# A change to a kernel

A Trainium2 kernel in raw Bass. Each change is traced through the code before it is run; then its result is given, and at the end why.

## The inputs

From the reference program:

~~~python
kernel_name = 'mk_prb_d1_jaxref_r8_0b5f7f'
~~~

The reference program's inputs, by name, type and shape:

~~~text
L0_attn_x: float32 [16, 256, 128]
L0_attn_Wqkv: float32 [128, 384]
L0_attn_bqkv: float32 [384]
L0_attn_Wout: float32 [128, 128]
L0_attn_bout: float32 [128]
L0_attn_omega: float32 [2, 16, 8, 32]
L0_attn_quad_nodes: float32 [2]
L0_attn_quad_weights: float32 [2]
L0_ffn_gamma_x: float32 [128]
L0_ffn_gamma_slot: float32 [128]
L0_ffn_slot_embeds: float32 [8, 64, 128]
L0_ffn_w1: float32 [128, 512]
L0_ffn_w2: float32 [512, 128]
~~~

## The kernel

This version passes the check below. Parts that the changes do not touch are left out, as marked.

~~~python
from contextlib import ExitStack
import concourse.bass as bass
from concourse import mybir
F32 = mybir.dt.float32
F32R = mybir.dt.float32r
F16 = mybir.dt.float16
BF16 = mybir.dt.bfloat16
ALU = mybir.AluOpType
ACT = mybir.ActivationFunctionType
AX_X = mybir.AxisListType.X
B, T, C = 16, 256, 128
HEADS, HD = 16, 8
R, M = 2, 32
GROUPS = HEADS // 4
QUADS = 4
TILES = T // 128
SLOTS = 512
NCH = SLOTS // 128
HID = 512
MCH = HID // 128
LN_EPS = 1e-5
NORM_FLOOR = 1e-24
VAR_FLOOR = NORM_FLOOR * LN_EPS / C
DEN_FLOOR = 1e-6
CLIP = 20.0
LOWEST = -3.0e38
BLOCKS = ((0, 0, 0, T, 0), (64, 64, 64, T, 64), (128, 0, 128, 192, 256), (192, 64, 128, T, 256))
LN_EXP = "natural_log_exp_and_others"
GELU = "gelu_and_others"
SQRT = "sqrt_and_others"
def count(b, per, extra):
    i, u = b
    if isinstance(i, int):
        return (2 * i + u) * per + extra
    return i * (2 * per) + (u * per + extra)
def landed(b, extra):
    i, u = b
    return i * 32 + 32 * extra
def after(eng, sem, value):
    if isinstance(value, int) and value <= 0:
        return
    eng.wait_ge(sem, value)
def hold(eng, sem, value):
    if isinstance(value, int) and value <= 0:
        return
    eng.wait_ge(sem, value)
    eng.nop(nofuse=True)
def v_col(a):
    return (HD + 1) * (a % 2)
def step(b, k):
    i, u = b
    u += k
    return (i + u // 2, u % 2)
def is_row(b, r):
    i, u = b
    return isinstance(i, int) and 2 * i + u == r
def run_rows(eng, row):
    for u in range(2):
        row((0, u), u == 0, True, True)
    with eng.Fori(1, B // 2 - 1) as i:
        for u in range(2):
            row((i, u), False, True, True)
    for u in range(2):
        row((B // 2 - 1, u), False, u == 0, False)
def build(nc, x, Wqkv, bqkv, Wout, bout, omega, nodes, weights, gamma_x, gamma_slot, slot_embeds,
          w1, w2, out):
    with ExitStack() as ctx:
        def sb(name, shape, dt=F32):
            return ctx.enter_context(nc.sbuf_tensor(name, shape, dt))
        def pb(name, shape):
            return ctx.enter_context(nc.psum_tensor(name, shape, F32))
        def sem(name):
            return ctx.enter_context(nc.semaphore(name))
# ... lines 74 to 98 left out
        om_scale = sb("om_scale", [128, R])
# ... lines 100 to 105 left out
        omega_f = sb("omega_f", [128, GROUPS, 128])
        omega_st = sb("omega_st", [128, GROUPS, 128], F16)
        omega_lo = sb("omega_lo", [128, GROUPS, 128], F16)
# ... lines 109 to 151 left out
        d_om = sem("d_om")
        d_dup = sem("d_dup")
# ... lines 154 to 160 left out
        d_bo = sem("d_bo")
# ... lines 162 to 170 left out
        f_root = sem("f_root")
# ... lines 172 to 174 left out
        om_s = sem("om_s")
# ... lines 176 to 205 left out
        st_zero = sem("st_zero")
# ... lines 207 to 238 left out
        slt_ok = sem("slt_ok")
        slh_ok = sem("slh_ok")
        sll_ok = sem("sll_ok")
        hd_ok = sem("hd_ok")
        ge_ok = sem("ge_ok")
        pr_ok = sem("pr_ok")
        prs_ok = sem("prs_ok")
        fi_ok = sem("fi_ok")
        rf_ok = sem("rf_ok")
        o1_ok = sem("o1_ok")
        o2_ok = sem("o2_ok")
        VE, VL, VY, VT, SG, NQ, NM, NL, NY, NT, CS, CT_ = range(12)
        def stacked(a):
            return stack[:, :, :, :, :, a, :].rearrange("p j k g u d -> p (j k g u) d")
        def parted():
            return qk_n[:, :, :].rearrange("p j (h d) -> p (j h) d", d=16)
        def home(b, g):
            if is_row(b, B - 1):
                return (x01, p_s)[g][:, :, 384:512]
            if g == 1:
                return x01[:, 1, 0:256].rearrange("p (j t) -> p j t", j=TILES)
            return p_s[:, :, 384:512]
        def heads_out(b):
            return p_t if is_row(b, B - 1) else x23
        def load_omega(eng):
            for u in range(2):
                for h in range(2):
                    row = 64 * u + HD * h
                    for r in range(R):
                        col = 64 * h + 32 * r
                        eng.dma_start(omega_f[row:row + HD, :, col:col + 32],
                                      omega[r].rearrange("(g q) d m -> q d g m", q=4)[2 * u + h]).then_inc(d_om, 16)
        def squares(eng, b):
            hold(eng, qkvs_ok, count(b, 1, 1))
            eng.tensor_tensor(qk_sq[:, :, :], qkv[:, :, 0:256], qkv[:, :, 0:256], ALU.mult).then_inc(sq_ok, 1)
        def qk_apply(eng, b):
            hold(eng, qk_nw, count(b, 3, 3))
            rn = small[:, NT, :].rearrange("p (j h a) -> p j h a", j=2, a=1).broadcast_to([128, 2, 32, HD])
            eng.tensor_tensor(qk_n[:, :, :].rearrange("p j (h d) -> p j h d", d=HD),
                              qkv[:, :, 0:256].rearrange("p j (h d) -> p j h d", d=HD), rn,
                              ALU.mult).then_inc(qkn_ok, 1)
        def stack_low(eng, b):
            hold(eng, sthi_ok, count(b, 1, 1))
            hold(eng, d_st, count(b, 16, 0))
            hold(eng, qkn_ok, count(b, 1, 1))
            eng.tensor_tensor(stacked(1), parted(), stacked(0), ALU.subtract).then_inc(stlo_ok, 1)
        block = ctx.enter_context(nc.Block())
        @block.sync
        def _(sp):
            def load_x(b, off):
                hold(sp, xg_ok, count(b, 1, -1))
                hold(sp, xr_ok, count(b, 1, -1))
                v = x[bass.ds(off, T), :].rearrange("(a p) c -> p a c", p=64)
                sp.dma_start(xin[0:64, b[1], :, :], v[:, 0:4:3, :]).then_inc(d_x[b[1]], 16)
                sp.dma_start(xin[64:128, b[1], :, :], v[:, 1:3, :]).then_inc(d_x[b[1]], 16)
            def store(b, off):
                hold(sp, o2_ok, count(b, 1, 1))
                v = out[bass.ds(off, T), :].rearrange("(a p) c -> p a c", p=64)
                sp.dma_start(v[:, 0:4:3, :], out_sb[0:64, b[1], :, :]).then_inc(d_out[b[1]], 16)
                sp.dma_start(v[:, 1:3, :], out_sb[64:128, b[1], :, :]).then_inc(d_out[b[1]], 16)
            def turn_stack(b):
                hold(sp, sthi_ok, count(b, 1, 1))
                hold(sp, stlo_ok, count(b, 1, 1))
                hold(sp, stcp_ok, count(b, 1, 1))
                hold(sp, ft_ok, count(b, 4, -4))
                hold(sp, fg_ok, count(b, 4, -4))
                sp.dma_start_transpose(stack_t[:, b[1], :, :, :, :].rearrange("p j k g t -> p (j k g) t"),
                                       stack[:, :, :, :, :, :, :].rearrange("p j k g u a d -> p (j k g u a d)")
                                       ).then_inc(d_st, 16)
            def place(b, k):
                i, u = b
                if isinstance(i, int):
                    return (2 * i + u + k) * T
                return sp.snap(i * (2 * T) + (u + k) * T)
            def spread(dst, src, n):
                return sp.dma_start(dst[:, :], src.rearrange("(a n) -> a n", a=1).broadcast_to([dst.shape[0], n]))
            first = x[0:T, :].rearrange("(a p) c -> p a c", p=64)
            sp.dma_start(xin[0:64, 0, :, :], first[:, 0:4:3, :]).then_inc(d_x[0], 16)
            for h in range(2):
                sp.dma_start(se_rows[:, 2 * h:2 * h + 2, :], slot_embeds[256 * h:256 * h + 256, :].rearrange(
                    "(c p) d -> p c d", p=128)).then_inc(d_se[h], 16)
            for dst, src in ((gx_col, gamma_x), (gs_col, gamma_slot)):
                sp.dma_start(dst[:, :], src.rearrange("(a n) -> a n", n=1)).then_inc(d_gs, 16)
            sp.wait_ge(om_zero, 1)
            load_omega(sp)
            load_x((0, 1), T)
            spread(bout_bc, bout, C).then_inc(d_bo, 16)
            sp.dma_start(w1_f[:, :], w1).then_inc(d_w1, 16)
            sp.dma_start(w2_sb[:, :, :], w2.rearrange("(c p) d -> p c d", p=128)).then_inc(d_late, 16)
            sp.dma_start(wout_sb[:, :], Wout).then_inc(d_late, 16)
            sp.wait_ge(om_s, 3)
            for u in range(2):
                o = 64 * u
                sp.dma_start(omega_st[o + 16:o + 32, :, :], omega_st[o:o + 16, :, :]).then_inc(d_dup, 16)
                sp.dma_start(omega_st[o + 32:o + 48, :, :], omega_lo[o:o + 16, :, :]).then_inc(d_dup, 16)
            sp.wait_ge(st_zero, 1)
            turn_stack((0, 0))
            def row(b, first, nxt, nxt2):
                if nxt2:
                    load_x(step(b, 2), place(b, 2))
                if not first:
                    turn_stack(b)
                if not first and not is_row(b, 1):
                    store(step(b, -2), place(b, -2))
            run_rows(sp, row)
            store((B // 2 - 1, 0), (B - 2) * T)
            sp.wait_ge(o2_ok, B)
            v = out[(B - 1) * T:B * T, :].rearrange("(a p) c -> p a c", p=64)
            sp.dma_start(v[:, 0:4:3, :], out_sb[0:64, 1, :, :]).then_inc(d_out[1], 16)
            for u in range(2):
                sp.wait_ge(d_out[u], 16 * B)
        LATE = 2
        @block.gpsimd
        def _(pool):
            pool.memset(ident[:, :], 1.0).then_inc(pool_id, 1)
            pool.wait_ge(pool_id, 1)
            pool.affine_select(out=ident[:, :], in_=ident[:, :], compare_op=ALU.is_equal, fill=0.0, base=0,
                               pattern=[[-1, 128]], channel_multiplier=1).then_inc(pool_id, 1)
            for dst, src, got in ((weight_c, weights, d_wt), (node_c, nodes, d_col)):
                for h in range(2):
                    pool.dma_start(dst[64 * h:64 * h + 64, :],
                                   src.rearrange("(r m n) -> r m n", m=1, n=1).broadcast_to([R, M, 1])
                                   ).then_inc(got, 16)
            pool.memset(stack[:, :, :, :, :, 3, :].rearrange("p j k g u d -> p (j k g u) d"), 0.0).then_inc(st_zero, 1)
            pool.memset(causal[:, :], 1.0).then_inc(pool_id, 1)
            pool.wait_ge(pool_id, 3)
            for o in (0, 256):
                last = pool.affine_select(out=causal[:, o:o + 128], in_=causal[:, o:o + 128], compare_op=ALU.is_ge,
                                          fill=0.0, base=0, pattern=[[1, 128]], channel_multiplier=-1)
            last.then_inc(pool_id, 1)
            pool.wait_ge(pool_id, 4)
            pool.memset(causal[0:64, 320:384], 0.0).then_inc(pool_id, 1)
            pool.memset(causal[64:128, 256:320], 1.0).then_inc(pool_id, 1)
            pool.wait_ge(pool_id, 6)
            pool.tensor_scalar(neg_ident[:, :], ident[:, :], -1.0, None, ALU.mult).then_inc(pool_id, 1)
            pool.memset(xg[:, :, :, C:C + 1], 1.0)
            pool.memset(proc[:, :, C:C + 1], 1.0)
            pool.wait_ge(vz_const, 1)
            for a in range(4):
                one = v_col(a) + HD
                last = pool.memset(vw[:, :, :, QUADS * a:QUADS * a + QUADS, one:one + 1], 1.0)
            last.then_inc(vz_const, 1)
            pool.wait_ge(vz_const, 2)
            def residual(b):
                hold(pool, d_x[b[1]], landed(b, 1))
                hold(pool, o1_ok, count(b, 1, -1))
                pool.tensor_tensor(xres[:, b[1], :, :], xin[:, b[1], :, :],
                                   bout_bc[:, :].rearrange("p (a c) -> p a c", a=1).broadcast_to([128, TILES, C]),
                                   ALU.add).then_inc(xr_ok, 1)
            def place_v(b):
                hold(pool, qkvs_ok, count(b, 1, 1))
                hold(pool, cx_ok, count(b, 4, -4))
                for a in range(4):
                    heads = slice(QUADS * a, QUADS * a + QUADS)
                    c = 256 + 32 * a
                    last = pool.tensor_copy(vw[:, b[1], :, heads, v_col(a):v_col(a) + HD],
                                            qkv[:, :, c:c + 32].rearrange("p j (h d) -> p j h d", d=HD))
                last.then_inc(v_ok, 1)
            def mask_pair(b, p):
                hold(pool, ev_ok, count(b, 2, p - 5))
                v = s_sb[:, p, :, :].rearrange("p k (a t) -> p k a t", t=128)[:, :, 0:3:2, :]
                m = causal[:, :].rearrange("p (k a t) -> p k a t", k=1, t=128)[:, :, 0:3:2, :].broadcast_to(
                    [128, 2, 2, 128])
                pool.tensor_tensor(v, v, m, ALU.mult).then_inc(mb_ok, 1)
            def mask_b(b, p):
                hold(pool, eb_ok, count(b, 6, p + 1))
                v = s_sb[:, p, 1, :].rearrange("p (a t) -> p a t", t=128)[:, 0:3:2, :]
                m = causal[:, :].rearrange("p (a t) -> p a t", t=128)[:, 0:3:2, :]
                pool.tensor_tensor(v, v, m, ALU.mult).then_inc(mb_ok, 1)
            pool.wait_ge(d_om, 16 * 8)
            pool.wait_ge(f_root, 1)
            for r in range(R):
                v = omega_f[:, :, :].rearrange("p g (h r m) -> p (g h) r m", h=2, r=R)[:, :, r, :]
                last = pool.tensor_scalar(v, v, om_scale[:, r:r + 1], None, ALU.mult)
            last.then_inc(om_s, 1)
            pool.wait_ge(om_s, 1)
            pool.tensor_copy(omega_st[:, :, :], omega_f[:, :, :]).then_inc(om_s, 1)
            pool.wait_ge(om_s, 2)
            pool.tensor_tensor(omega_lo[:, :, :], omega_f[:, :, :], omega_st[:, :, :], ALU.subtract).then_inc(om_s, 1)
            pool.wait_ge(d_bo, 16)
            residual((0, 0))
            place_v((0, 0))
            pool.wait_ge(w1_s, 2)
            pool.tensor_tensor(w1_lo[:, :], w1_f[:, :], w1_hi[:, :].bitcast(F32), ALU.subtract).then_inc(w1_split, 1)
            def first_row():
                b, b1 = (0, 0), (0, 1)
                residual(b1)
                squares(pool, b1)
                mask_b(b, 0)
                mask_b(b, 1)
                place_v(b1)
                mask_b(b, 2)
                mask_b(b, 3)
                qk_apply(pool, b1)
                hold(pool, qkn_ok, count(b1, 1, 1))
                hold(pool, d_st, count(b1, 16, 0))
                pool.tensor_copy(stacked(2), parted()).then_inc(stcp_ok, 1)
                stack_low(pool, b1)
                mask_b(b, 4)
                mask_b(b, 5)
            def row(b, first, nxt, nxt2):
                b1, bp = step(b, 1), step(b, -1)
                if first:
                    first_row()
                    return
                mask_pair(bp, 6)
                mask_pair(bp, 7)
                if nxt:
                    residual(b1)
                    squares(pool, b1)
                mask_b(b, 0)
                mask_b(b, 1)
                if nxt:
                    qk_apply(pool, b1)
                    stack_low(pool, b1)
                mask_b(b, 2)
                mask_b(b, 3)
                if nxt:
                    place_v(b1)
                mask_b(b, 4)
                mask_b(b, 5)
# ... lines 460 to 462 left out
            m = causal[:, :].rearrange("p (a t) -> p a t", t=128)[:, 0:3:2, :]
            pool.tensor_tensor(v, v, m, ALU.mult).then_inc(mb_ok, 1)
        @block.scalar
        def _(act):
            def ln_exp(src, log, y, w, done, got):
                nc.scalar.activation(small[:, log, 0:w], small[:, src, 0:w], ACT.Ln).then_inc(done, 1)
                after(act, done, got)
                nc.scalar.activation(small[:, y, 0:w], small[:, log, 0:w], ACT.Exp, scale=-0.5).then_inc(done, 1)
            def ln_root(b):
                after(act, ln_s, count(b, 3, 3))
                ln_exp(VE, VL, VY, 4, ln_a, count(b, 2, 1))
            def xt_high(b):
                after(act, tr_ok, count(b, 1, 1))
                src = x23 if is_row(b, 1) else x01
                nc.scalar.activation(xt_hi[:, b[1], :], src[:, 0, 0:T], ACT.Copy).then_inc(xth_ok, 1)
            def qk_root(b):
                after(act, red_ok, count(b, 2, 2))
                ln_exp(NM, NL, NY, 64, qk_a, count(b, 2, 1))
            def stack_high(b):
                after(act, qkn_ok, count(b, 1, 1))
                after(act, d_st, count(b, 16, 0))
                nc.scalar.activation(stacked(0), parted(), ACT.Copy).then_inc(sthi_ok, 1)
            def feature_exp(b, g):
                after(act, cl_ok, count(b, 4, g + 1))
                after(act, sb_ok, count(b, 8, 2 * g - 2))
                k = 2 * g % 4
                nc.scalar.activation(feat[:, k:k + 2, :], arg[:, k:k + 2, :], ACT.Exp,
                                     bias=f_bias[:, 0:1]).then_inc(fe_ok, 1)
            def evac_b(b, p):
                after(act, sb_ok, count(b, 8, p + 1))
                after(act, cx_ok, count(b, 4, p // 2 - 3))
                nc.scalar.activation(s_sb[:, p, 1, :], (p_s, p_t)[p % 2][:, 1, 0:384], ACT.Copy).then_inc(eb_ok, 1)
            def evac_pair(b, p):
                after(act, sa_ok, count(b, 8, p + 1))
                after(act, sb_ok, count(b, 8, p + 1))
                after(act, cx_ok, count(b, 4, p // 2 - 3))
                nc.scalar.activation(s_sb[:, p, :, :], (p_s, p_t)[p % 2][:, :, 0:384], ACT.Copy).then_inc(ev_ok, 1)
            def ctx_copy(b, g):
                after(act, cx_ok, count(b, 4, 2 * g + 2))
                after(act, ct_ok, count(b, 1, 0))
                nc.scalar.activation(ctx_sb[:, g, :].rearrange("p (j t) -> p j t", j=TILES), home(b, g),
                                     ACT.Copy).then_inc(cs_ok, 1)
            def attn_copy(b):
                after(act, ab_ok, count(b, 1, 1))
                after(act, wo_ok, count(b, 1, 0))
                nc.scalar.activation(attn_t[:, :], heads_out(b)[:, 1, 0:T], ACT.Copy).then_inc(as_ok, 1)
            def dispatch_exp(b):
                for j in range(TILES):
                    after(act, shd_ok, count(b, 2, j + 1))
                    nc.scalar.activation(disp[:, j, :], x01[:, j, :], ACT.Exp).then_inc(ed_ok, 1)
            def combine_exp(b):
                after(act, shc_ok, count(b, 1, 1))
                nc.scalar.activation(comb_t[:, :, :], x23[:, :, :], ACT.Exp).then_inc(ec_ok, 1)
            def slots_high(b):
                after(act, slt_ok, count(b, 1, 1))
                nc.scalar.activation(slot_hi[:, :], x01[:, 0, :], ACT.Copy).then_inc(slh_ok, 1)
            def gelu(b, half):
                after(act, hd_ok, count(b, 2, half + 1))
                nc.scalar.activation(hid_t[:, 2 * half:2 * half + 2, :], (x01, x23)[half][:, :, :],
                                     ACT.Gelu).then_inc(ge_ok, 1)
            def proc_copy(b, h):
                after(act, pr_ok, count(b, 2, h + 1))
                nc.scalar.activation(proc[:, 2 * h:2 * h + 2, 0:C],
                                     x01[:, h, 0:256].rearrange("p (c d) -> p c d", d=C), ACT.Copy).then_inc(prs_ok, 1)
            def spread(dst, src, n):
                return act.dma_start(dst[:, :], src.rearrange("(a n) -> a n", a=1).broadcast_to([dst.shape[0], n]))
# ... lines 529 to 535 left out
            ln_root(b0)
            for h in range(2):
                act.wait_ge(d_se[h], 16)
                for c in (2 * h, 2 * h + 1):
                    last = nc.scalar.activation(junk[:, c, :], se_rows[:, c, :], ACT.Square,
                                                accum_out=small[:, CS, c:c + 1])
                if h == 0:
                    xt_high(b0)
            last.then_inc(se_ss, 1)
            act.wait_ge(se_cl, 1)
            nc.scalar.activation(small[:, CT_, 4:8], small[:, CT_, 0:4], ACT.Ln).then_inc(se_a, 1)
            act.wait_ge(se_a, 1)
            nc.scalar.activation(small[:, CT_, 8:12], small[:, CT_, 4:8], ACT.Exp, scale=-0.5).then_inc(se_a, 1)
            nc.scalar.preload_act_table_set(SQRT)
            act.wait_ge(f_in, 1)
            nc.scalar.activation(om_scale[:, :], node_b2[:, :], ACT.Sqrt)
            nc.scalar.activation(coef[:, :], weight_pos[:, :], ACT.Sqrt).then_inc(f_root, 1)
            act.wait_ge(se_t, 1)
            act.wait_ge(gs_s, 1)
            nc.scalar.activation(se_hi[:, :], x01[:, 1, :], ACT.Copy, scale=g_col[:, 0:1]).then_inc(se_h, 1)
            nc.scalar.preload_act_table_set(LN_EXP)
            qk_root(b0)
            act.wait_ge(f_pos, 1)
            nc.scalar.activation(coef_ln[:, :], coef_pos[:, :], ACT.Ln).then_inc(f_ln, 1)
            stack_high(b0)
            nc.scalar.activation(stacked(2), parted(), ACT.Copy).then_inc(stcp_ok, 1)
            act.wait_ge(d_w1, 16)
            nc.scalar.activation(w1_hi[:, :], w1_f[:, :], ACT.Copy, scale=gx_col[:, 0:1]).then_inc(w1_s, 1)
            act.wait_ge(w1_s, 1)
            nc.scalar.activation(w1_f[:, :], w1_f[:, :], ACT.Copy, scale=gx_col[:, 0:1]).then_inc(w1_s, 1)
            ln_root(b1)
            def first_row():
                b, b2 = b0, step(b0, 2)
                dispatch_exp(b)
                combine_exp(b)
                xt_high(b1)
                slots_high(b)
                act.wait_ge(f_ok, 1)
                feature_exp(b, 0)
                feature_exp(b, 1)
                evac_b(b, 0)
                evac_b(b, 1)
                nc.scalar.preload_act_table_set(GELU)
                gelu(b, 0)
                evac_b(b, 2)
                evac_b(b, 3)
                gelu(b, 1)
                nc.scalar.preload_act_table_set(LN_EXP)
                qk_root(b1)
                ln_root(b2)
                proc_copy(b, 0)
                proc_copy(b, 1)
                feature_exp(b, 2)
                stack_high(b1)
                xt_high(b2)
                feature_exp(b, 3)
                evac_b(b, 4)
                evac_b(b, 5)
            def row(b, first, nxt, nxt2):
                if first:
                    first_row()
                    return
                b1, b2, bp = step(b, 1), step(b, 2), step(b, -1)
                evac_pair(bp, 6)
                evac_pair(bp, 7)
                ctx_copy(bp, 0)
                dispatch_exp(b)
                combine_exp(b)
                feature_exp(b, 0)
                if nxt2:
                    ln_root(b2)
                slots_high(b)
                evac_b(b, 0)
                feature_exp(b, 1)
                evac_b(b, 1)
                ctx_copy(bp, 1)
                evac_b(b, 2)
                if nxt:
                    qk_root(b1)
                evac_b(b, 3)
                nc.scalar.preload_act_table_set(GELU)
                gelu(b, 0)
                if nxt:
                    stack_high(b1)
                gelu(b, 1)
                if nxt:
                    nc.scalar.activation(stacked(2), parted(), ACT.Copy).then_inc(stcp_ok, 1)
                nc.scalar.preload_act_table_set(LN_EXP)
                proc_copy(b, 0)
                proc_copy(b, 1)
                if nxt:
                    attn_copy(bp)
                feature_exp(b, 2)
                feature_exp(b, 3)
                if nxt2:
                    xt_high(b2)
                evac_b(b, 4)
                evac_b(b, 5)
                if not nxt:
                    attn_copy(bp)
            run_rows(act, row)
            last_row = (B // 2 - 1, 1)
            act.wait_ge(sb_ok, 8 * B - 1)
            nc.scalar.activation(s_sb[:, 6, 1, :], p_s[:, 1, 0:384], ACT.Copy).then_inc(te_ok, 1)
            ctx_copy(last_row, 0)
            ctx_copy(last_row, 1)
# ... lines 642 to 646 left out
        def _(dve):
            def newton(src, y, t, w, done, base, extra):
                ys, ts = small[:, y, 0:w], small[:, t, 0:w]
                nc.vector.scalar_tensor_tensor(ts, ys, -0.5, ys, ALU.mult, ALU.mult).then_inc(done, 1)
                after(dve, done, count(base, 3, extra - 2))
                nc.vector.tensor_tensor(ts, ts, small[:, src, 0:w], ALU.mult).then_inc(done, 1)
                after(dve, done, count(base, 3, extra - 1))
                nc.vector.scalar_tensor_tensor(ts, ts, 1.5, ys, ALU.add, ALU.mult).then_inc(done, 1)
                after(dve, done, count(base, 3, extra))
            def ln_stats(b):
                after(dve, d_x[b[1]], landed(b, 1))
                for j in range(TILES):
                    last = nc.vector.bn_stats(bn6[:, j, :], xin[:, b[1], j, :])
                last.then_inc(ln_s, 1)
                hold(dve, ln_s, count(b, 3, 1))
                for j in range(TILES):
                    last = nc.vector.bn_aggr(mv[:, j, :], bn6[:, j, :])
                last.then_inc(ln_s, 1)
                after(dve, ln_s, count(b, 3, 2))
                nc.vector.tensor_scalar(small[:, VE, 0:2], mv[:, :, 1], LN_EPS, None, ALU.add)
                nc.vector.tensor_scalar(small[:, VE, 2:4], mv[:, :, 1], VAR_FLOOR, None, ALU.max).then_inc(ln_s, 1)
            def ln_newton(b):
                after(dve, ln_a, count(b, 2, 2))
                after(dve, ln_s, count(b, 3, 3))
                newton(VE, VY, VT, 4, ln_n, b, 3)
            def ln_scale(b):
                after(dve, sl_ok, count(b, 2, -2))
                for j in range(TILES):
                    last = nc.vector.tensor_scalar(xg[:, b[1], j, 0:C], xin[:, b[1], j, :], mv[:, j, 0:1],
                                                   small[:, VT, 2 + j:3 + j], ALU.subtract, ALU.mult)
                last.then_inc(xg_ok, 1)
                for j in range(TILES):
                    last = nc.vector.tensor_scalar(small[:, SG, j:j + 1], small[:, VT, j:j + 1],
                                                   small[:, VE, 2 + j:3 + j], small[:, VT, 2 + j:3 + j],
                                                   ALU.mult, ALU.mult)
                last.then_inc(sg_ok, 1)
            def xt_low(b):
                after(dve, xth_ok, count(b, 1, 1))
                src = x23 if is_row(b, 1) else x01
                nc.vector.tensor_tensor(xt_lo[:, b[1], :], src[:, 0, 0:T], xt_hi[:, b[1], :].bitcast(F32),
                                        ALU.subtract).then_inc(xtl_ok, 1)
            def qkv_bias(b):
                after(dve, sg_ok, count(b, 1, 1))
                after(dve, v_ok, count(b, 1, 0))
                after(dve, qkn_ok, count(b, 1, 0))
                for j in range(TILES):
                    after(dve, qkv_ok, count(b, 2, j + 1))
                    last = nc.vector.scalar_tensor_tensor(qkv[:, j, :], x23[:, j, 0:384], small[:, SG, j:j + 1],
                                                          bqkv_bc[:, :], ALU.mult, ALU.add)
                last.then_inc(qkvs_ok, 1)
            def qk_norms(b):
                after(dve, sq_ok, count(b, 1, 1))
                nc.vector.tensor_reduce(small[:, NQ, :], qk_sq[:, :, :].rearrange("p j (h d) -> p (j h) d", d=HD),
                                        AX_X, ALU.add).then_inc(red_ok, 1)
                after(dve, red_ok, count(b, 2, 1))
                nc.vector.tensor_scalar(small[:, NM, :], small[:, NQ, :], NORM_FLOOR, None,
                                        ALU.max).then_inc(red_ok, 1)
            def qk_newton(b):
                after(dve, qk_a, count(b, 2, 2))
                after(dve, red_ok, count(b, 2, 2))
                newton(NM, NY, NT, 64, qk_nw, b, 3)
            def clip(b, g):
                after(dve, ft_ok, count(b, 4, g + 1))
                after(dve, fg_ok, count(b, 4, g + 1))
                after(dve, fe_ok, count(b, 4, g - 1))
                k = 2 * g % 4
                nc.vector.tensor_scalar(arg[:, k:k + 2, :], (p_s, p_t)[g % 2][:, :, :], f_low[:, 0:1], f_high[:, 0:1],
                                        ALU.max, ALU.min).then_inc(cl_ok, 1)
            def evac_a(b, p):
                after(dve, sa_ok, count(b, 8, p + 1))
                after(dve, cx_ok, count(b, 4, p // 2 - 3))
                nc.vector.tensor_tensor(s_sb[:, p, 0, :], (p_s, p_t)[p % 2][:, 0, 0:384], causal[:, :],
                                        ALU.mult).then_inc(ea_ok, 1)
            def ctx_norm(b):
                after(dve, ct_ok, count(b, 1, 1))
                t = heads_out(b)[:, 0, :].rearrange("p (g j q r) -> p g j q r", g=2, j=TILES, q=QUADS)
                for j in range(TILES):
                    last = nc.vector.tensor_scalar(
                        den[:, j, :].rearrange("p (g k q) -> p g q k", g=2, q=QUADS),
                        t[:, :, j, :, HD:HD + 10:9], DEN_FLOOR, None, ALU.max)
                last.then_inc(dn_ok, 1)
                after(dve, dn_ok, count(b, 1, 1))
                nc.vector.reciprocal(rden[:, :, :], den[:, :, :]).then_inc(rd_ok, 1)
                after(dve, rd_ok, count(b, 1, 1))
                after(dve, ab_ok, count(b, 1, 0))
                for a in range(4):
# ... lines 733 to 735 left out
                    last = nc.vector.tensor_tensor(
                        attn[:, :, 32 * a:32 * a + 32].rearrange("p j (q d) -> p j q d", d=HD), rows, rn, ALU.mult)
                last.then_inc(at_ok, 1)
            def token_maximum(b, j):
                after(dve, lt_ok, count(b, 2, 0))
                after(dve, lg_ok, count(b, 2, j + 1))
                nc.vector.tensor_scalar(log_sb[:, j, :], x01[:, j, :], 1.0, LOWEST, ALU.mult, ALU.max,
                                        accum_out=maxima[:, 4 + j:5 + j]).then_inc(lc_ok, 1)
            def slot_maxima(b):
                for h in range(2):
                    after(dve, lt_ok, count(b, 2, h + 1))
                    nc.vector.tensor_reduce(maxima[:, 2 * h:2 * h + 2], x23[:, h, :].rearrange("p (c t) -> p c t", t=T),
                                            AX_X, ALU.max).then_inc(mx_ok, 1)
            def slots_norm(b, half):
                after(dve, sl_ok, count(b, 2, half + 1))
                v = x01[:, half, 0:258].rearrange("p (c d) -> p c d", d=129)
                nc.vector.reciprocal(slot_rs[:, half, :], v[:, :, C]).then_inc(slr_ok, 1)
                after(dve, slr_ok, count(b, 2, half + 1))
                rs = slot_rs[:, half, :].rearrange("p (c d) -> p c d", d=1).broadcast_to([128, 2, C])
                nc.vector.tensor_tensor(slot_v[:, 2 * half:2 * half + 2, :], v[:, :, 0:C], rs,
                                        ALU.mult).then_inc(slv_ok, 1)
            def slots_low(b):
                after(dve, slh_ok, count(b, 1, 1))
                nc.vector.tensor_tensor(slot_lo[:, :], x01[:, 0, :], slot_hi[:, :].bitcast(F32),
                                        ALU.subtract).then_inc(sll_ok, 1)
            def add_experts(b):
                after(dve, fi_ok, count(b, 1, 1))
                v = x23[:, 0, 0:258].rearrange("p (j d) -> p j d", d=129)
                nc.vector.reciprocal(comb_rs[:, :], v[:, :, C]).then_inc(rf_ok, 1)
                after(dve, rf_ok, count(b, 1, 1))
                after(dve, xr_ok, count(b, 1, 1))
                for j in range(TILES):
                    last = nc.vector.scalar_tensor_tensor(ffn_res[:, b[1], j, :], v[:, j, 0:C], comb_rs[:, j:j + 1],
                                                          xres[:, b[1], j, :], ALU.mult, ALU.add)
                last.then_inc(o1_ok, 1)
            def add_attention(b):
                after(dve, wo_ok, count(b, 1, 1))
                after(dve, o1_ok, count(b, 1, 1))
                after(dve, d_out[b[1]], landed(b, 0))
                nc.vector.tensor_tensor(out_sb[:, b[1], :, :],
                                        heads_out(b)[:, 1, 256:512].rearrange("p (j c) -> p j c", j=2), ffn_res[:, b[1], :, :],
                                        ALU.add).then_inc(o2_ok, 1)
            b0, b1 = (0, 0), (0, 1)
            nc.vector.memset(s_sb[:, 0, 0, :], 0.0).then_inc(s_zero, 1)
            nc.vector.memset(omega_f[:, :, :], 0.0).then_inc(om_zero, 1)
            nc.vector.memset(vw[:, :, :, :, :], 0.0).then_inc(vz_const, 1)
            ln_stats(b0)
# ... lines 783 to 787 left out
            nc.vector.tensor_tensor(wqkv_lo[:, :], wqkv_f[:, :], wqkv_hi[:, :].bitcast(F32),
                                    ALU.subtract).then_inc(wq_split, 1)
            xt_low(b0)
            dve.wait_ge(se_ss, 1)
            nc.vector.tensor_scalar(small[:, CT_, 0:4], small[:, CS, 0:4], NORM_FLOOR, None, ALU.max).then_inc(se_cl, 1)
            dve.wait_ge(se_a, 2)
            ys, ts = small[:, CT_, 8:12], small[:, CT_, 12:16]
            nc.vector.scalar_tensor_tensor(ts, ys, -0.5, ys, ALU.mult, ALU.mult).then_inc(se_nw, 1)
            dve.wait_ge(se_nw, 1)
            nc.vector.tensor_tensor(ts, ts, small[:, CT_, 0:4], ALU.mult).then_inc(se_nw, 1)
# ... lines 798 to 857 left out
            def row(b, first, nxt, nxt2):
                if first:
                    first_row()
                    return
                b1, b2, bp = step(b, 1), step(b, 2), step(b, -1)
                for j in range(TILES):
                    token_maximum(b, j)
                slot_maxima(b)
                if nxt2:
                    ln_stats(b2)
                clip(b, 0)
                slots_norm(b, 0)
                slots_norm(b, 1)
                clip(b, 1)
                if nxt:
                    qkv_bias(b1)
                evac_a(b, 0)
                evac_a(b, 1)
                slots_low(b)
                if nxt:
                    qk_norms(b1)
                evac_a(b, 2)
                evac_a(b, 3)
                if nxt:
                    qk_newton(b1)
                if nxt2:
                    ln_newton(b2)
                if nxt2:
                    ln_scale(b2)
                clip(b, 2)
                if nxt:
                    ctx_norm(bp)
                clip(b, 3)
                if nxt:
                    add_experts(b)
                else:
                    ctx_norm(bp)
                if nxt2:
                    xt_low(b2)
                if nxt:
                    add_attention(bp)
                evac_a(b, 4)
                evac_a(b, 5)
# ... lines 901 to 911 left out
        def _(pe):
            def three(dst, a_hi, a_lo, w_hi, w_lo, start, stop):
                for i, (a, w) in enumerate(((a_hi, w_hi), (a_hi, w_lo), (a_lo, w_hi))):
                    mm = nc.tensor.matmul(dst, a, w, start=start and i == 0, stop=stop and i == 2,
                                          skip_group_check=True)
                return mm
            def transposes(b):
                after(pe, xg_ok, count(b, 1, 1))
                after(pe, prs_ok, count(b, 2, -3))
                if is_row(b, 1):
                    pe.wait_ge(ec_ok, 1)
                dst = x23 if is_row(b, 1) else x01
                for j in range(TILES):
                    mm = nc.tensor.transpose(dst[:, 0, 128 * j:128 * j + 128], xg[:, b[1], j, 0:C], ident[:, :])
                mm.then_inc(tr_ok, 1)
            def qkv_product(b):
                after(pe, xtl_ok, count(b, 1, 1))
                after(pe, xth_ok, count(b, 1, 1))
                after(pe, ec_ok, count(b, 1, 0))
                for j in range(TILES):
                    sl = slice(128 * j, 128 * j + 128)
                    three(x23[:, j, 0:384], xt_hi[:, b[1], sl], xt_lo[:, b[1], sl], wqkv_hi[:, :], wqkv_lo[:, :],
                          True, True).then_inc(qkv_ok, 1)
# ... lines 935 to 964 left out
            def context(b, a):
                dst = home(b, a // 2)
                one_bank = a // 2 == 1 and not is_row(b, B - 1)
                for kt, j in ((0, 0), (0, 1), (1, 1)):
                    for q in range(QUADS):
                        p = 2 * a + q // 2
                        o = 128 * (kt + j)
                        mm = nc.tensor.matmul(dst[32 * q:32 * q + 32, j, :], vw[:, b[1], kt, QUADS * a + q, :],
                                              s_sb[:, p, q % 2, o:o + 128],
                                              start=(kt == 0 and a % 2 == 0 and not (one_bank and j == 1)),
                                              stop=(kt == j and a % 2 == 1), skip_group_check=True)
                mm.then_inc(cx_ok, 1)
            def lump_low(b, last):
                after(pe, v_ok, count(b, 1, 1))
                after(pe, ea_ok, count(b, 6, 4))
                after(pe, mb_ok, count(b, 8, 4))
                if last:
                    pe.wait_ge(prs_ok, 2 * B)
                else:
                    after(pe, ev_ok, count(b, 2, 1))
                context(b, 0)
                context(b, 1)
            def lump_high(b, last):
                after(pe, ea_ok, count(b, 6, 6))
                if last:
                    pe.wait_ge(tl_ok, 3)
                    pe.wait_ge(mb_ok, 8 * B - 1)
                else:
                    after(pe, mb_ok, count(b, 8, 8))
                    after(pe, slv_ok, count(b, 2, 4))
                context(b, 2)
                context(b, 3)
            def ctx_transposed(b):
                after(pe, cs_ok, count(b, 2, 2))
                if is_row(b, B - 1):
                    pe.wait_ge(tl_ok, 3)
                else:
                    after(pe, ge_ok, count(b, 2, 4))
                for g in range(2):
                    for j in range(TILES):
                        o = 256 * g + 128 * j
                        mm = nc.tensor.transpose(heads_out(b)[:, 0, o:o + 128], ctx_sb[:, g, 128 * j:128 * j + 128], ident[:, :])
                mm.then_inc(ct_ok, 1)
            def attn_back(b):
                after(pe, at_ok, count(b, 1, 1))
                for j in range(TILES):
                    mm = nc.tensor.transpose(heads_out(b)[:, 1, 128 * j:128 * j + 128], attn[:, j, :], ident[:, :])
                mm.then_inc(ab_ok, 1)
            def attention_out(b):
                after(pe, as_ok, count(b, 1, 1))
                for j in range(TILES):
                    mm = nc.tensor.matmul(heads_out(b)[:, 1, 256 + 128 * j:384 + 128 * j], attn_t[:, 128 * j:128 * j + 128],
                                          wout_sb[:, :], start=True, stop=True, skip_group_check=True)
                mm.then_inc(wo_ok, 1)
            def logits_tokens(b, nxt):
                if nxt and not is_row(b, 0):
                    after(pe, xth_ok, count(b, 1, 2))
                    after(pe, xtl_ok, count(b, 1, 2))
                else:
                    after(pe, xth_ok, count(b, 1, 1))
                    after(pe, xtl_ok, count(b, 1, 1))
                after(pe, prs_ok, count(b, 2, 0))
                hi, lo = xt_hi[:, b[1], :], xt_lo[:, b[1], :]
                for j in range(TILES):
                    sl = slice(128 * j, 128 * j + 128)
                    three(x01[:, j, :], hi[:, sl], lo[:, sl], se_hi[:, :], se_lo[:, :], True, False).then_inc(lg_ok, 1)
            def logits_turned(b):
                after(pe, lc_ok, count(b, 2, 2))
                for c in range(NCH):
                    if c % 2 == 0:
                        after(pe, (o1_ok, o2_ok)[c // 2], count(b, 1, -(c // 2)))
                    for j in range(TILES):
                        o = T * (c % 2) + 128 * j
                        mm = nc.tensor.matmul(x23[:, c // 2, o:o + 128], log_sb[:, j, 128 * c:128 * c + 128],
                                              ident[:, :], start=(j == 0 and c % 2 == 0), stop=False,
                                              is_transpose=True, skip_group_check=True)
                    if c % 2 == 1:
                        mm.then_inc(lt_ok, 1)
            def shift(b):
                after(pe, mx_ok, count(b, 2, 2))
                for j in range(TILES):
                    for c in range(NCH):
                        mm = nc.tensor.matmul(x01[:, j, 128 * c:128 * c + 128],
                                              maxima[:, c:c + 1].broadcast_to([128, 128]), neg_ident[:, :],
                                              start=False, stop=True, skip_group_check=True)
                    mm.then_inc(shd_ok, 1)
                ni = neg_ident[:, :].rearrange("p (a t) -> p a t", a=1).broadcast_to([128, 2, 128])
                for h in range(2):
                    for j in range(TILES):
                        v = x23[:, h, :].rearrange("p (c t) -> p c t", c=2)[:, :, 128 * j:128 * j + 128]
                        mm = nc.tensor.matmul(v, maxima[:, 4 + j:5 + j].broadcast_to([128, 128]), ni,
                                              start=False, stop=True, skip_group_check=True)
                mm.then_inc(shc_ok, 1)
            def slot_sums(b, half):
                after(pe, ed_ok, count(b, 2, 2))
                for c in (2 * half, 2 * half + 1):
                    for j in range(TILES):
                        mm = nc.tensor.matmul(x01[:, half, 129 * (c % 2):129 * (c % 2) + 129],
                                              disp[:, j, 128 * c:128 * c + 128], xg[:, b[1], j, :],
                                              start=(j == 0), stop=(j == TILES - 1), skip_group_check=True)
                mm.then_inc(sl_ok, 1)
            def slots_transposed(b):
                after(pe, slv_ok, count(b, 2, 2))
                for c in range(NCH):
                    mm = nc.tensor.transpose(x01[:, 0, 128 * c:128 * c + 128], slot_v[:, c, :], ident[:, :])
                mm.then_inc(slt_ok, 1)
# ... lines 1071 to 1085 left out
            def processed_low(b):
                after(pe, ge_ok, count(b, 2, 1))
                for m in (0, 1):
                    for c in range(NCH):
                        o = 128 * (c % 2)
                        nc.tensor.matmul(x01[:, c // 2, o:o + 128], hid_t[:, m, 128 * c:128 * c + 128],
                                         w2_sb[:, m, :], start=(m == 0 and c % 2 == 0), stop=False,
                                         skip_group_check=True)
            def processed_high(b):
                after(pe, ge_ok, count(b, 2, 2))
                for c in range(NCH):
                    o = 128 * (c % 2)
                    for m in (2, 3):
                        mm = nc.tensor.matmul(x01[:, c // 2, o:o + 128], hid_t[:, m, 128 * c:128 * c + 128],
                                              w2_sb[:, m, :], start=False, stop=(m == 3), skip_group_check=True)
                    if c % 2 == 1:
                        mm.then_inc(pr_ok, 1)
            def combine(b, chunks):
                after(pe, ec_ok, count(b, 1, 1))
                after(pe, at_ok, count(b, 1, 0))
                for c in chunks:
                    if c % 2 == 0:
                        after(pe, prs_ok, count(b, 2, c // 2 + 1))
                    for j in range(TILES):
                        mm = nc.tensor.matmul(x23[:, 0, 129 * j:129 * j + 129], comb_t[:, c, 128 * j:128 * j + 128],
                                              proc[:, c, :], start=(c == 0 and j == 0), stop=(c == NCH - 1),
                                              skip_group_check=True)
                if c == NCH - 1:
                    mm.then_inc(fi_ok, 1)
            def zeros(n):
                for u in range(n):
                    nc.tensor.matmul(p_s[:, u % 2, 0:384], ident[:, :], s_sb[:, 0, 0, :], start=True, stop=True)
            b0, b1 = (0, 0), (0, 1)
            pe.wait_ge(pool_id, 2)
            pe.wait_ge(s_zero, 1)
            zeros(4)
            transposes(b0)
            pe.wait_ge(wq_split, 2)
            qkv_product(b0)
            pe.wait_ge(se_ok, 1)
            for c in range(NCH):
                mm = nc.tensor.transpose(x01[:, 1, 128 * c:128 * c + 128], se_n[:, c, :], ident[:, :])
            mm.then_inc(se_t, 1)
            zeros(4)
            pe.wait_ge(vz_const, 2)
            pe.wait_ge(pool_id, 7)
            def first_row():
                b, b2 = b0, step(b0, 2)
                pe.wait_ge(se_h, 1)
                pe.wait_ge(se_l, 1)
                logits_tokens(b, True)
                zeros(2)
                logits_turned(b)
                zeros(1)
                shift(b)
                slot_sums(b, 0)
                transposes(b1)
                slot_sums(b, 1)
                pe.wait_ge(d_dup, 64)
                pe.wait_ge(om_s, 3)
                project(b, 0)
                project(b, 1)
                slots_transposed(b)
                qkv_product(b1)
                pe.wait_ge(w1_split, 1)
                pe.wait_ge(w1_s, 1)
                pe.wait_ge(d_late, 16 * LATE)
                hidden(b, True, True, 0)
                scores(b, 0)
                scores(b, 1)
                hidden(b, True, True, 1)
                scores(b, 2)
                scores(b, 3)
                processed_low(b)
                project(b, 2)
                project(b, 3)
                processed_high(b)
                combine(b, (0, 1, 2, 3))
# ... lines 1164 to 1166 left out
            def row(b, first, nxt, nxt2):
                if first:
                    first_row()
                    return
                b1, b2, bp = step(b, 1), step(b, 2), step(b, -1)
                logits_tokens(b, nxt)
                scores(bp, 6)
                scores(bp, 7)
                logits_turned(b)
                lump_low(bp, False)
                shift(b)
                project(b, 0)
                project(b, 1)
                slot_sums(b, 0)
                slot_sums(b, 1)
                if nxt:
                    qkv_product(b1)
                slots_transposed(b)
                scores(b, 0)
                scores(b, 1)
                lump_high(bp, False)
                scores(b, 2)
                scores(b, 3)
                hidden(b, first, nxt, 0)
                hidden(b, first, nxt, 1)
                project(b, 2)
                project(b, 3)
                processed_low(b)
                ctx_transposed(bp)
                processed_high(b)
                if nxt:
                    attn_back(bp)
                    combine(b, (0, 1, 2, 3))
                    attention_out(bp)
                    if nxt2:
                        transposes(b2)
                scores(b, 4)
                scores(b, 5)
                if not nxt:
                    attn_back(bp)
# ... lines 1207 to 1218 left out
_INS = ['L0_attn_x', 'L0_attn_Wqkv', 'L0_attn_bqkv', 'L0_attn_Wout', 'L0_attn_bout', 'L0_attn_omega',
        'L0_attn_quad_nodes', 'L0_attn_quad_weights', 'L0_ffn_gamma_x', 'L0_ffn_gamma_slot',
        'L0_ffn_slot_embeds', 'L0_ffn_w1', 'L0_ffn_w2']
def kernel(**inputs):
# ... lines 1223 to 1229 left out
    for name in _INS:
# ... lines 1231 to 1234 left out
        args.append(nc.dram_tensor(f"in_{name}_dram", a.shape, _mybir.dt.from_np(a.dtype), kind="ExternalInput").ap())
    args.append(nc.dram_tensor("out_0_dram", (B * T, C), _mybir.dt.float32, kind="ExternalOutput").ap())
# ... lines 1237 to 1240 left out
~~~

## The check

Each version is built for the chip and then run in the instruction-level simulator with its race detector on. The run must end, and the outputs must be finite and agree with the reference within bounds. A version can fail by a data race, a semaphore race, a deadlock, NaN or inf, wrong values, a read of memory that it has not written, or a refusal by the build. The simulator fills memory that was never written with NaN and refuses most reads of bytes that still belong to an earlier tile.

## Change 1, to the kernel above

~~~diff
--- before.py
+++ after.py
@@ -260,6 +260,8 @@
             return p_s[:, :, 384:512]
         def heads_out(b):
             return p_t if is_row(b, B - 1) else x23
+        def omega_part(t, r):
+            return t[:, :, :].rearrange("p g (h r m) -> p (g h) r m", h=2, r=R)[:, :, r, :]
         def load_omega(eng):
             for u in range(2):
                 for h in range(2):
@@ -326,13 +328,16 @@
             sp.dma_start(w1_f[:, :], w1).then_inc(d_w1, 16)
             sp.dma_start(w2_sb[:, :, :], w2.rearrange("(c p) d -> p c d", p=128)).then_inc(d_late, 16)
             sp.dma_start(wout_sb[:, :], Wout).then_inc(d_late, 16)
+            sp.wait_ge(om_s, 1)
+            for u in range(2):
+                o = 64 * u
+                sp.dma_start(omega_st[o + 16:o + 32, :, :], omega_st[o:o + 16, :, :]).then_inc(d_dup, 16)
+            sp.wait_ge(st_zero, 1)
+            turn_stack((0, 0))
             sp.wait_ge(om_s, 3)
             for u in range(2):
                 o = 64 * u
-                sp.dma_start(omega_st[o + 16:o + 32, :, :], omega_st[o:o + 16, :, :]).then_inc(d_dup, 16)
                 sp.dma_start(omega_st[o + 32:o + 48, :, :], omega_lo[o:o + 16, :, :]).then_inc(d_dup, 16)
-            sp.wait_ge(st_zero, 1)
-            turn_stack((0, 0))
             def row(b, first, nxt, nxt2):
                 if nxt2:
                     load_x(step(b, 2), place(b, 2))
@@ -405,18 +410,10 @@
                 v = s_sb[:, p, 1, :].rearrange("p (a t) -> p a t", t=128)[:, 0:3:2, :]
                 m = causal[:, :].rearrange("p (a t) -> p a t", t=128)[:, 0:3:2, :]
                 pool.tensor_tensor(v, v, m, ALU.mult).then_inc(mb_ok, 1)
-            pool.wait_ge(d_om, 16 * 8)
-            pool.wait_ge(f_root, 1)
-            for r in range(R):
-                v = omega_f[:, :, :].rearrange("p g (h r m) -> p (g h) r m", h=2, r=R)[:, :, r, :]
-                last = pool.tensor_scalar(v, v, om_scale[:, r:r + 1], None, ALU.mult)
-            last.then_inc(om_s, 1)
-            pool.wait_ge(om_s, 1)
-            pool.tensor_copy(omega_st[:, :, :], omega_f[:, :, :]).then_inc(om_s, 1)
+            pool.wait_ge(d_bo, 16)
+            residual((0, 0))
             pool.wait_ge(om_s, 2)
             pool.tensor_tensor(omega_lo[:, :, :], omega_f[:, :, :], omega_st[:, :, :], ALU.subtract).then_inc(om_s, 1)
-            pool.wait_ge(d_bo, 16)
-            residual((0, 0))
             place_v((0, 0))
             pool.wait_ge(w1_s, 2)
             pool.tensor_tensor(w1_lo[:, :], w1_f[:, :], w1_hi[:, :].bitcast(F32), ALU.subtract).then_inc(w1_split, 1)
@@ -557,8 +554,18 @@
             qk_root(b0)
             act.wait_ge(f_pos, 1)
             nc.scalar.activation(coef_ln[:, :], coef_pos[:, :], ACT.Ln).then_inc(f_ln, 1)
+            act.wait_ge(d_om, 16 * 8)
+            for r in range(R):
+                last = nc.scalar.activation(omega_part(omega_st, r), omega_part(omega_f, r), ACT.Copy,
+                                            scale=om_scale[:, r:r + 1])
+            last.then_inc(om_s, 1)
             stack_high(b0)
             nc.scalar.activation(stacked(2), parted(), ACT.Copy).then_inc(stcp_ok, 1)
+            act.wait_ge(om_s, 1)
+            for r in range(R):
+                last = nc.scalar.activation(omega_part(omega_f, r), omega_part(omega_f, r), ACT.Copy,
+                                            scale=om_scale[:, r:r + 1])
+            last.then_inc(om_s, 1)
             act.wait_ge(d_w1, 16)
             nc.scalar.activation(w1_hi[:, :], w1_f[:, :], ACT.Copy, scale=gx_col[:, 0:1]).then_inc(w1_s, 1)
             act.wait_ge(w1_s, 1)
@@ -586,8 +593,8 @@
                 proc_copy(b, 0)
                 proc_copy(b, 1)
                 feature_exp(b, 2)
+                xt_high(b2)
                 stack_high(b1)
-                xt_high(b2)
                 feature_exp(b, 3)
                 evac_b(b, 4)
                 evac_b(b, 5)
@@ -1134,9 +1141,9 @@
                 pe.wait_ge(se_h, 1)
                 pe.wait_ge(se_l, 1)
                 logits_tokens(b, True)
+                zeros(3)
+                logits_turned(b)
                 zeros(2)
-                logits_turned(b)
-                zeros(1)
                 shift(b)
                 slot_sums(b, 0)
                 transposes(b1)
~~~

### Trace

1. The hunks, in order.
 - New helper `omega_part(t, r)`: a view of `omega_f` or `omega_st`, [128, 8, 32] for each r.
 - sync: the two duplications `omega_st[o:o+16]` to `omega_st[o+16:o+32]` now follow `sp.wait_ge(om_s, 1)`. `turn_stack((0, 0))` follows them, and the two `omega_lo` copies come after `om_s` 3.
 - gpsimd: the scaling of `omega_f` and the copy to `omega_st` are removed, with the waits on `d_om` 128, `f_root` 1 and `om_s` 1. `residual((0, 0))` moves ahead of the `omega_lo` subtraction.
 - scalar: waits `d_om` 128, writes scaled `omega_st` (`om_s` becomes 1), later scales `omega_f` in place (`om_s` becomes 2).
 - scalar `first_row`: `xt_high(b2)` moves before `stack_high(b1)`.
 - tensor `first_row`: `zeros(2)` becomes `zeros(3)`, and `zeros(1)` becomes `zeros(2)`. These write `p_s`.

2. Does `omega_part` cover the tensor? The 128 columns split as h=2, r=2, m=32. For each r the view has 4*2=8 blocks at stride 64, each of 32 elements. r=0 takes columns 0..31 and 64..95, and r=1 takes the rest. Both loops together write all of `omega_st`, every partition included. Operands are SBUF fp32 in and fp16 or fp32 out, with a [128,1] scale, which is a form the Trainium skill gives for ACTIVATE. Covered and legal.

3. Is `om_scale` visible to the ScalarE reads, now that gpsimd's wait on `f_root` is gone? It is written by the Sqrt just before the `coef` Sqrt. After both, `qk_root(b0)` issues Ln with `qk_a` and then runs `after(act, done, 1)`. The skill calls this queue strict FIFO, and the Ln stands behind the `om_scale` Sqrt. The wait on `qk_a` therefore passes only after later work of the same engine has completed. This is the same kind of implication by which `f_root`, attached to the `coef` instruction, covered `om_scale` for gpsimd. Closed by that wait.

4. Is `omega_f` complete? DVE memsets it with `om_zero`, sync waits `om_zero` 1 and issues 2*2*2=8 loads on `d_om`, and scalar waits 128 = 8*16. The zeros and the loaded blocks are both ordered before the reads. The in-place pass reads and rewrites `omega_f` after `act.wait_ge(om_s, 1)`, so the first pass has finished reading. Gpsimd reads `omega_f` at `om_s` 2, after the in-place pass. These uses hold.

5. Counts of `om_s`: scalar gives 1, then scalar gives 2 after waiting for 1, then gpsimd gives 3 after waiting for 2. The three increments form a chain, and no wait can be met by a different increment. `d_dup` still totals 4*16=64, matching `pe.wait_ge(d_dup, 64)`.

6. Who touches `omega_st` between `om_s` 1 and 3? Sync, at `om_s` 1:
 `sp.dma_start(omega_st[o + 16:o + 32, :, :], omega_st[o:o + 16, :, :])`
 With o=0 and o=64 it writes partitions 16..31 and 80..95. Gpsimd, at `om_s` 2:
 `pool.tensor_tensor(omega_lo[:, :, :], omega_f[:, :, :], omega_st[:, :, :], ALU.subtract)`
 It reads all 128 partitions of `omega_st`, including 16..31 and 80..95. Formerly both DMAs stood behind `sp.wait_ge(om_s, 3)`, the completion of this very read.

7. Does any other line order the two? DMA before read would need gpsimd, or scalar before giving `om_s` 2, to know the DMA complete, as by a wait on `d_dup`. Gpsimd waits `d_bo` 16, whatever `residual` holds (`d_x`; its `o1_ok` value is 0 and is skipped), and `om_s` 2. `d_bo` belongs to a DMA issued before the duplications. Scalar between its two increments runs `stack_high(b0)`, whose waits are `qkn_ok` 1 and `d_st` 0, the latter skipped. It then waits `om_s` 1. None carries `d_dup`; its printed wait is the tensor engine's, on another path.

8. Read before DMA would need sync to wait for `om_s` 3 ahead of the duplications. It waits only for 1 there, and the value 3 comes after `turn_stack`. Issue order says nothing here, since DMA data lands on its own engines and only the full semaphore count shows completion. So a write and a read of the same bytes stand unordered.

9. Does it matter that rows 16..31 of `omega_lo` are not used? The later copies take only `omega_lo[o:o+16]`, that is partitions 0..15 and 64..79, so the final numbers likely stay right. The overlap in `omega_st` bytes is real all the same, and the race detector judges accesses. The DMA's own source, partitions 0..15 and 64..79, meets only reads in this window.

10. Deadlock on sync from putting `turn_stack((0, 0))` before the `om_s` 3 wait? It needs `sthi_ok`, `stlo_ok` and `stcp_ok`. The first and last come from scalar just after `om_s` 1, and scalar does not need the `omega_lo` copies. The `stlo_ok` producer for row 0 lies in left-out lines. In the printed lines, gpsimd's omega step needs `om_s` 2, which needs no `d_st`. No cycle shows.

11. `xt_high(b2)` ahead of `stack_high(b1)`: it waits `tr_ok` 3, from `transposes(b2)`, whose place in the first row is left out. By its own lines it needs `xg_ok` 3 and `prs_ok` 1. `proc_copy(b, 0)` has been issued earlier on scalar, and nothing printed makes it need the row 1 stack. Both orders also precede `feature_exp(b, 3)`. No fault shown.

12. Extra `zeros` calls write `p_s` banks with start and stop before `project(b, 0)` is issued, reading `ident` and `s_sb[:, 0, 0, :]`. `evac_a(b, 0)` writes the latter only after `sa_ok`, signalled by later scores on the in-order matmul stream. Harmless.

13. Weighing: the only fault found is the pair in step 6, unordered on every schedule because no wait links them, and it comes in the setup before the first row. The forecast is a data race on `omega_st` partitions 16..31 and 80..95, between sync's duplication DMA and gpsimd's subtraction, with values probably unharmed.

Verdict before the run: it fails with a data race (chance of passing: 7 in 100).

### Result

The version failed with a data race.

~~~text
RaceCondition: Single-core race (core 0)
READ(omega_st) without proper synchronization with prior op WRITE(omega_st) that updates d_dup to 16, but this READ only waited on d_dup >= 0. The prior op is SDMA packets on HWDGE queue of SP (qSPDynamicHW) engines 0,1,2,3,4,5,6,7,8,9,10,11,12,13,14,15 (#19 on engine 0).
Prior Instruction I-73 :  SP DMACopy wait:S[om_s]>=1 out=[dt.float16@omega_st_set+8192:[[512, 16], [1, 512]]] in=[dt.float16@omega_st_set:[[512, 16], [1, 512]]] queue=qSPDynamicHW mode=Copy oob_is_err=True cce_op=AluOpType.bypass single_packet=False ant_dge_precooked=False  update:S[d_dup]+=16
Current Instruction I-290 :  PL TensorTensor wait:S[om_s]>=2 out=[dt.float16@omega_lo_set:[[512, 128], [1, 512]]] in=[dt.float32@omega_f_set:[[512, 128], [1, 512]], dt.float16@omega_st_set:[[512, 128], [1, 512]]] op=AluOpType.subtract  update:S[om_s]++1
~~~

## Trying a fix

Steps 6 to 8 found this fault. I-73 is the `o` = 0 duplication, writing `omega_st` partitions 16..31 at `om_s` 1; I-290 is the 128-partition subtraction at `om_s` 2, having waited on `d_dup` for 0. A repair can place both duplications, 32 counts, before that read; step 7's missing wait is the place.

~~~diff
--- before.py
+++ after.py
@@ -414,4 +414,5 @@
             residual((0, 0))
             pool.wait_ge(om_s, 2)
+            pool.wait_ge(d_dup, 32)
             pool.tensor_tensor(omega_lo[:, :, :], omega_f[:, :, :], omega_st[:, :, :], ALU.subtract).then_inc(om_s, 1)
             place_v((0, 0))
~~~

Two DMAs of 16 give exactly 32, so the subtraction reads after both have landed. The other two `d_dup` increments follow `om_s` 3, which the subtraction gives after this wait, so they cannot be miscounted. Sync issues the duplications at `om_s` 1, before `turn_stack`, and needs nothing later from gpsimd, so no new cycle shows. What remains is a fault hidden behind the first, in left-out lines or in the moved `xt_high(b2)`; a pass is likely. Chance of passing: 87 in 100.

The patched version passed the check.

The run confirms the cure in the simulator; no chip ran it. Both duplications now land before the subtraction reads, and the change's earlier start for them is kept. The wait gives up the overlap of those two DMAs with the subtraction and the row 0 `place_v` behind it, though the printed copies of `omega_lo` use only rows that the duplications do not write. The moved `xt_high(b2)` and the extra `zeros` were not tested alone.

## Why change 1 failed

The deciding rule, from the Trainium skill's DMA page, is that a DMA's data is known to be there only at its semaphore's full count. A wait on `om_s` says nothing of `d_dup`. Before the change, `sp.wait_ge(om_s, 3)` put both duplications behind the subtraction's completion. The copy for `o` = 64 has the same fault by the same lines. The racing rows of `omega_lo` are not among those copied, so by the printed lines only the checker objects; `project` is left out.

The trace in hindsight. Steps 6 to 8 decided it, and the failing run confirms them for the first copy. Step 7 has a false number: "its `o1_ok` value is 0"; `count((0, 0), 1, -1)` is -1, which `hold` also skips, so the finding stands. Steps 10 and 11 lean on left-out lines, for the row 0 `stlo_ok` producer and the place of `transposes(b2)`, and step 12 on those of `scores` and `project`. The patched version's pass settles their doubts about deadlock and race for the simulator only.

To carry over. When a DMA is moved ahead of a semaphore wait, list every access to the bytes it writes, and every write of the bytes it reads, that the old wait had kept before it. Include reads whose results in those bytes are not used, such as those of an instruction over the whole buffer, and find what still orders each against the DMA.
